# A change to a kernel

A Trainium2 kernel in raw Bass. Each change is traced through the code before it is run; then its result is given, and at the end why.

## The inputs

From the reference program:

~~~python
kernel_name = 'mk_sandwich_d1_jaxref_r4_c8e2fa'
_drawn_inputs = setup_inputs
def setup_inputs(seed: int=0):
    np.random.seed(seed)
    _w = jnp.asarray
    def _L0_attn_setup():
        import jax, jax.numpy as jnp
        import numpy as np
        B, N, D = (2, 512, 256)
        H = 16
        HD = D // H
        ROPE_BASE = 10000.0
        def _rotate_half(t):
            t = t.reshape(*t.shape[:-1], -1, 2)
            x1, x2 = (t[..., 0], t[..., 1])
            return jnp.stack((-x2, x1), axis=-1).reshape(*t.shape[:-2], -1)
        def _apply_rope(t, cos, sin):
            return t * cos + _rotate_half(t) * sin
        key = jax.random.key(seed)
        ks = jax.random.split(key, 5)
        s = 0.02
        return {'x': jax.random.normal(ks[0], (B, N, D), dtype=jnp.float32), 'qkv_w': jax.random.normal(ks[1], (3 * D, D), dtype=jnp.float32) * s, 'qkv_b': jax.random.normal(ks[2], (3 * D,), dtype=jnp.float32) * s, 'proj_w': jax.random.normal(ks[3], (D, D), dtype=jnp.float32) * s, 'proj_b': jax.random.normal(ks[4], (D,), dtype=jnp.float32) * s}
    _L0_attn_in = _L0_attn_setup()
    def _L0_ffn_setup():
        import jax, jax.numpy as jnp
        import numpy as np
        D_MODEL, D_FF, RANK = (256, 1024, 64)
        B, S = (4, 1024)
        key = jax.random.key(seed)
        ks = jax.random.split(key, 7)
        return {'x': jax.random.normal(ks[0], (B, S, D_MODEL), dtype=jnp.float32), 'U1': jax.random.normal(ks[1], (D_MODEL, RANK), dtype=jnp.float32) * 0.02, 'V1': jax.random.normal(ks[2], (RANK, D_FF), dtype=jnp.float32) * 0.02, 'b1': jnp.zeros((D_FF,), dtype=jnp.float32), 'U2': jax.random.normal(ks[3], (D_FF, RANK), dtype=jnp.float32) * 0.02, 'V2': jax.random.normal(ks[4], (RANK, D_MODEL), dtype=jnp.float32) * 0.02, 'b2': jnp.zeros((D_MODEL,), dtype=jnp.float32)}
    _L0_ffn_in = _L0_ffn_setup()
    _d = {'L0_attn_x': _L0_attn_in['x'], 'L0_attn_qkv_w': _L0_attn_in['qkv_w'], 'L0_attn_qkv_b': _L0_attn_in['qkv_b'], 'L0_attn_proj_w': _L0_attn_in['proj_w'], 'L0_attn_proj_b': _L0_attn_in['proj_b'], 'L0_ffn_U1': _L0_ffn_in['U1'], 'L0_ffn_V1': _L0_ffn_in['V1'], 'L0_ffn_b1': _L0_ffn_in['b1'], 'L0_ffn_U2': _L0_ffn_in['U2'], 'L0_ffn_V2': _L0_ffn_in['V2'], 'L0_ffn_b2': _L0_ffn_in['b2']}
    _x0 = _d['L0_attn_x']
    _d['L0_attn_x'] = jax.random.normal(jax.random.fold_in(jax.random.key(seed), 1), (8, 1024, 256), dtype=_x0.dtype)
    del _x0
    return _d
def setup_inputs(seed=0):
    import zlib
    import numpy as np
    out = dict(_drawn_inputs(seed))
    spreads = {'L0_ffn_b1': (0.0, 0.1), 'L0_ffn_b2': (0.0, 0.1)}
    factors = {'L0_ffn_U1': 3.368, 'L0_ffn_V1': 3.797}
    for name, (base, spread) in spreads.items():
        noise = np.random.default_rng([zlib.crc32(name.encode()), seed]).standard_normal(out[name].shape)
        drawn = base * np.exp(spread * noise) if base else spread * noise
        out[name] = jnp.asarray(drawn.astype(out[name].dtype))
    for name, factor in factors.items():
        out[name] = (out[name] * factor).astype(out[name].dtype)
    return out
~~~

## The kernel

This version passes the check below. Parts that the changes do not touch are left out, as marked.

~~~python
import numpy as np
import concourse.bass as bass
from concourse import mybir
from contextlib import ExitStack
class Sig:
    def __init__(self, handle):
        self.h, self.n = handle, 0
    def now(self):
        return self, self.n
class Line:
    def __init__(self):
        self.steps, self.seen = [], {}
    def wait(self, *events):
        for e in events:
            if e is None:
                continue
            sig, value = e
            if value > self.seen.get(id(sig), 0):
                self.seen[id(sig)] = value
                self.steps.append((None, sig, value))
    def do(self, fn, sig=None, inc=1):
        self.steps.append((fn, sig, inc))
        if sig is None:
            return None
        sig.n += inc
        return sig, sig.n
    def run(self, eng):
        for fn, sig, value in self.steps:
            if fn is None:
                eng.wait_ge(sig.h, value)
            else:
                ins = fn(eng)
                if sig is not None:
                    ins.then_inc(sig.h, value)
def block_kernel(nc, x, w_qkv, b_qk, b_v, w_proj, b_proj, u1, v1, b1, u2, v2, b2,
                 tab_cos, tab_sin, tri, eye, out):
    fp32, bf16, fp32r = mybir.dt.float32, mybir.dt.bfloat16, mybir.dt.float32r
    ALU, ACT, AX = mybir.AluOpType, mybir.ActivationFunctionType, mybir.AxisListType
    NB, NT, D, FF, RK = 8, 1024, 256, 1024, 64
    NG = 4 * NB
    TERMS_Q, TERMS_K = (0, 0, 0, 1, 1, 2), (0, 1, 2, 0, 1, 0)
    EPS = 1e-5
    SLOTS = 12
    LAG = 3
    LEAD = 15
    LOAD = 21
    WIDTHS = [(0, 0), (0, 1), (0, 2), (0, 3)] + [(1, j) for j in range(8)]
# ... lines 48 to 53 stand in the diff
    mid_rows = mid.rearrange("(c t p) d -> c p t d", p=128, t=4)
    out_rows = out.rearrange("b (c t p) d -> (b c) p t d", p=128, t=4)
    with ExitStack() as ctx:
        used = []
        def sem(name):
            used.append(Sig(ctx.enter_context(nc.semaphore(name))))
            return used[-1]
        with ExitStack() as mem:
            def sb(name, shape, dt=fp32):
                return mem.enter_context(nc.sbuf_tensor(name, shape, dt))
            XH = sb("XH", [128, 4, D])
            XT = sb("XT", [128, 2, NT])
            EO = sb("EO", [128, 4, 512])
            TA = sb("TA", [128, 2, 512])
            TB = sb("TB", [128, 2, 512])
            PARTS = sb("PARTS", [128, 3, 4, 512], bf16)
            WQ = sb("WQ", [128, 2, 768])
            COS = sb("COS", [128, NT])
            SIN = sb("SIN", [128, NT])
            X = [sb("X0", [128, 8, D]), None, sb("X2", [128, 8, D])]
            QK = [None] * 3
            for i in (2, 0, 1):
                QK[i] = sb(f"QK{i}", [99, 2, 4, NT], bf16)
            PB = [sb(f"PB{i}", [128, 4, 512]) for i in range(4)]
            V = [sb(f"V{i}", [128, 8, 16, 17]) for i in range(2)]
            BQ = sb("BQ", [128, 4])
            BQS = sb("BQS", [128, 4])
            BV = sb("BV", [128, 2])
            BVW = sb("BVW", [128, 2, 128])
            TRI = sb("TRI", [128, 512])
# ... lines 84 to 89 left out
            M = [sb(f"M{i}", [128, 4, 8]) for i in range(2)]
            MB = [sb(f"MB{i}", [128, 4, 4]) for i in range(2)]
            NR = sb("NR", [128, 32])
            NS = [sb(f"NS{i}", [128, 96], bf16) for i in range(2)]
            NSROW = [sb(f"NSROW{i}", [96, 128], bf16) for i in range(2)]
            X[1] = sb("X1", [128, 8, D])
            OT = [sb(f"OT{i}", [128, 512]) for i in range(1)]
            AT = sb("AT", [128, 8, D])
            ATT = sb("ATT", [128, 2, 512])
            YS = [sb(f"Y{i}", [128, 4, D]) for i in range(2)]
            WP = sb("WP", [128, 2, D])
            BP = sb("BP", [128, D])
            IDF = sb("IDF", [128, 128])
            HALF = sb("HALF", [128, 4])
# ... lines 104 to 106 left out
        NP = NB
        def sb(name, shape, dt=fp32):
            return ctx.enter_context(nc.sbuf_tensor(name, shape, dt))
# ... lines 110 to 116 left out
        B2 = sb("F_B2", [128, D])
# ... lines 118 to 125 left out
        FXH = [sb(f"F_XH{i}", [128, 4, D]) for i in range(4)]
        V1S = FXH[3][:, :, :].rearrange("p a d -> p (a d)")
        X1 = [sb(f"F_X{i}", [128, 2, 4, D]) for i in range(3)]
        H = [sb("F_H0", [128, 2, 8, 512])]
        YF = [[sb(f"F_Y{n}{i}", [128, 8] + w) for n, w in (("ST", [6]), ("MV", [2]), ("VE", []), ("RS", []), ("NM", []))]
              for i in range(2)]
        H += [sb("F_H1", [128, 2, 8, 512])]
        X1 += [sb(f"F_X{i}", [128, 2, 4, D]) for i in (3, 4)]
        FQ = [sb(f"F_Q{i}", [128, 512]) for i in range(2)]
        FY = [sb(f"F_Y{i}", [128, 2, 4, D]) for i in range(2)]
        MX = [ctx.enter_context(nc.psum_tensor(f"MX{i}", [128, 512], fp32)) for i in range(3)]
        SS = [ctx.enter_context(nc.psum_tensor(f"SS{i}", [128, 512], fp32)) for i in range(3)]
        PV = ctx.enter_context(nc.psum_tensor("PV", [128, 512], fp32))
        MI = ctx.enter_context(nc.psum_tensor("MI", [128, 512], fp32))
        TP, PP, QP = MX
# ... lines 141 to 146 stand in the diff
        s_ln = sem("s_ln")
        s_pow = sem("s_pow")
        s_xh = sem("s_xhat")
        s_mi = sem("s_misc_pe")
# ... lines 151 to 159 stand in the diff
        s_mc = sem("s_max_chain")
        s_st = sem("s_score_pe")
        s_ex = sem("s_exp")
        s_sel = sem("s_select")
        s_pv = sem("s_pv")
        s_ot = sem("s_out_copy")
        s_y = sem("s_y")
        s_yn = sem("s_ynorm")
        s_pw2 = sem("s_pow2")
        s_res = sem("s_residual")
# ... lines 170 to 203 stand in the diff
                e1 = dve.do(lambda e, j=j: e.bn_stats(stat[:, j, :], src(j)), sig)
            return e1
        def deviation(stats, free, stat, mv, ve, rs, sig, s_pw):
            dve.wait(stats)
            for j in range(4):
                e1 = dve.do(lambda e, j=j: e.bn_aggr(mv[:, j, :], stat[:, j, :]), sig)
            dve.wait(e1)
            e2 = dve.do(lambda e: e.tensor_scalar(ve[:, :], mv[:, :, 1], EPS, None, ALU.add), sig)
            dve.wait(free)
            pool.wait(e2, free)
            return pool.do(lambda e: e.tensor_tensor(rs[:, :], ve[:, :], HALF[:, :], ALU.pow), s_pw)
        v_done = {}
        part_done = {}
        load_done = {}
        xt_free = {}
        def prep(b):
            xb = X[b % 3]
            cell = {}
# ... lines 222 to 228 stand in the diff
                    cell["pow"] = deviation(cell["st"], ev.get("xh"), ST, MV, VE, RS, s_ln, s_pow)
                def rows(j0):
                    def start():
                        if j0 == 0:
                            dve.wait(cell["pow"])
                            cell["nm"] = dve.do(lambda e: e.scalar_tensor_tensor(
                                out=NM[:, :], in0=MV[:, :, 0], scalar=-1.0, in1=RS[:, :],
                                op0=ALU.mult, op1=ALU.mult), s_ln)
                        act.wait(cell["nm"], cell.get("xh_free"))
                        for j in (j0, j0 + 1):
                            ev["xh"] = cell["xh"] = act.do(lambda e, j=j: e.activation(
                                XH[:, j, :], xb[:, 4 * c + j, :], ACT.Identity,
                                scale=RS[:, j:j + 1], bias=NM[:, j:j + 1]), s_xh)
                    return start, None
                return stats(0), stats(2), (start, None), rows(0), rows(2)
            def bank():
                n = cell["n"] = cell.get("n", -1) + 1 if b == 0 else 0
                where, key = [(ev, "misc")] + [(ev, ("ss", i)) for i in range(3)] + [(ev["mx"], i) for i in range(3)], n % 7
# ... lines 247 to 250 left out
                held = store[name] if name in (0, 1, 2) else store.get(name)
                return ([MI] + SS + MX)[key], held, freed
            def xt(c, k):
                def start():
                    m, free, _ = cell["bank"] = bank()
                    pe.wait(cell["xh"], free)
                    for j in range(4):
                        fn = (lambda e, j=j: e.transpose(m[:, 128 * j:128 * j + 128],
                                                         XH[:, j, 128 * k:128 * k + 128], IDF[:, :]))
                        cell["xh_free"] = pe.do(fn, s_mi if j == 3 else None)
                def finish():
                    act.wait(cell["xh_free"], v_done.get(b - 1))
                    m, _, freed = cell["bank"]
                    cell["xt", c] = freed(act.do(lambda e: e.activation(
                        XT[:, k, 512 * c:512 * c + 512], m[:, :], ACT.Copy), s_mia))
                return start, finish
# ... lines 267 to 273 stand in the diff
                            start=(k == 0), stop=(k == 1)))
                        cell["qk"] = pe.do(fn, s_mi if k == 1 else None)
                def finish():
                    act.wait(cell["qk"], ev.get(("eo", m // 2)))
                    m_, _, freed = cell["bank"]
                    cell["eo", m] = freed(act.do(lambda e: e.activation(
                        EO[:, m, :], m_[:, :], ACT.Identity, bias=BQS[:, m:m + 1],
                        scale=0.25 if m < 2 else 1.0), s_mia))
# ... lines 282 to 317 stand in the diff
                            lambda e: e.tensor_tensor(part(2), pair, part(1), ALU.subtract), sig)
                    else:
                        sp.wait(cell["c", p], load_done.get(4 * (b - 2) + 3), ev.get(("parts", p)))
                        for s in range(3):
                            for a in range(2):
                                dst = split[b % 2, s, p, :, 8 * a:8 * a + 8, 512 * c:512 * c + 512]
                                ev["parts", p] = part_done[b, p, c] = dma(
                                    dst.rearrange("h f t -> h f t"), PARTS[:, s, 2 * p + a, :], s_out[p])
                return start, None
            def values(j0):
                def start():
                    m_, free, _ = cell["bank"] = bank()
                    pe.wait(cell["xt", 0], cell["xt", 1], free)
                    for j in (j0, j0 + 1):
                        for k in range(2):
                            fn = (lambda e, j=j, k=k: e.matmul(
                                m_[:, 256 * (j - j0):256 * (j - j0) + 256], XT[:, k, 128 * j:128 * j + 128],
                                WQ[:, k, 512:768], start=(k == 0), stop=(k == 1)))
                            cell["v"] = pe.do(fn, s_mi if (j, k) == (j0 + 1, 1) else None)
                    if j0 == 6:
                        v_done[b] = cell["v"]
                def finish():
                    act.wait(cell["v"], ev.get(("pv", b - 2)))
                    m_, _, freed = cell["bank"]
                    ev["v", b] = freed(act.do(lambda e: e.activation(
                        V[b % 2][:, j0:j0 + 2, :, 0:16],
                        m_[:, :].rearrange("p (j h d) -> p j h d", j=2, h=16), ACT.Copy), s_mia))
                return start, finish
            def start_load():
                if b >= 2:
                    sp.wait(ev.get(("res", b - 3)))
                    dma(xb[:, :, :], x_rows[b], s_x[b % 3])
                cell["x"] = s_x[b % 3].now()
            load = (start_load, None)
            l0, l1 = ln(0), ln(1)
            at = [(0, 1, l0[0]), (0, 3, l0[1]), (1, 1, l0[2]), (3, 1, l0[3]), (4, 1, l0[4]), (5, 0, xt(0, 0)),
                  (4, 3, l1[0]), (5, 1, l1[1]), (5, 3, l1[2]), (6, 0, xt(0, 1)), (7, 1, l1[3]), (8, 1, l1[4])]
            for c in range(2):
                z = 17 * c
                at += [(z + 7, 0, qk(c, 0)), (z + 8, 0, qk(c, 1)), (z + 10, 0, qk(c, 2)), (z + 11, 0, qk(c, 3))]
                at += [(z + 9 + n, 1, rope(c, 0, n)) for n in range(3)]
                at += [(z + 13 + n, 1, rope(c, 1, n)) for n in range(3)]
                at += [(z + 13, 3, parts(c, 0, 0)), (z + 17, 3, parts(c, 1, 0)), (z + 16, 1, parts(c, 0, 1)),
                       (z + 18, 1, parts(c, 1, 1)), (z + 18, 3, parts(c, 0, 2)), (z + 19, 1, parts(c, 0, 3)),
                       (z + 20, 3, parts(c, 1, 2)), (z + 21, 1, parts(c, 1, 3)), (z + 21, 3, parts(c, 0, 4)),
# ... lines 363 to 394 stand in the diff
            acc = MB[g % 2][:, h, t - 4:t - 3] if part else M[g % 2][:, h, t:t + 1]
            if diag:
                ev["mx"][i] = max_ev[g] = dve.do(lambda e: e.tensor_tensor_reduce(
                    MX[i][:, 0:n], MX[i][:, 0:n], TRI[:, 512 - n:512], 1.0, -3.0e38, ALU.add, ALU.max, acc), s_mv)
            else:
                ev["mx"][i] = max_ev[g] = dve.do(lambda e: e.tensor_reduce(acc, MX[i][:, 0:n], AX.X, ALU.max), s_mv)
        def chain(g):
            m, mb, ns, row = M[g % 2], MB[g % 2], NS[g % 2], NSROW[g % 2]
            cell = {}
            flat = m[:, :, :].rearrange("p h t -> p (h t)")
            def start():
                dve.wait(max_ev[g], ev.get(("ns", g - 2)))
                e1 = dve.do(lambda e: e.tensor_tensor(m[:, :, 4:8], m[:, :, 4:8], mb[:, :, :], ALU.max), s_mc)
                dve.wait(e1)
                e1 = dve.do(lambda e: e.tensor_scalar(ns[:, 0:32], flat, -1.0, None, ALU.mult), s_mc)
                dve.wait(e1)
                e1 = ev["chain", g] = dve.do(lambda e: e.scalar_tensor_tensor(
                    out=NR[:, :], in0=flat, scalar=-1.0, in1=ns[:, 0:32], op0=ALU.mult, op1=ALU.subtract), s_mc)
# ... lines 413 to 415 left out
                cell["ns"] = dve.do(lambda e: e.tensor_tensor(ns[:, 64:96], NR[:, :], ns[:, 32:64], ALU.subtract), s_mc)
            def turn():
                pe.wait(cell["ns"], ev["misc"])
                cell["t"] = ev["ns", g] = pe.do(lambda e: e.transpose(
                    MI[0:96, 0:64].bitcast(bf16), ns[:, :], IDB[:, :]), s_mi)
            def finish():
                act.wait(cell["t"], shift_done.get(g - 2))
                ev["misc"] = e1 = act.do(lambda e: e.activation(row[:, :], MI[0:96, 0:64].bitcast(bf16), ACT.Copy), s_mia)
                sp.wait(e1, ev.get(("qk", g - 3)))
                for s in range(3):
                    shift_done[g] = dma(QK[g % 3][96 + s:97 + s, 0, :, :].rearrange("a h (t p) -> a (h t) p", p=128),
                                        row[32 * s:32 * s + 32, :], s_sh[g % 3])
            return (start, None), (turn, finish)
        st_count = [0]
        def score(g, s, h):
            c, j = WIDTHS[s]
            r, off = QK[g % 3], max(0, 128 * (j - 4 * c))
# ... lines 433 to 435 left out
            buf = PB[(SLOTS * g + s) % 4]
            pe.wait(shift_done[g], load_done[g], ev.get(("ss", i)))
# ... lines 438 to 440 left out
            if s == SLOTS - 1:
                ev["qk", g] = e1
            act.wait(e1, ev["pb"][(SLOTS * g + s) % 4])
# ... lines 444 to 452 left out
        def product(g, s):
# ... lines 454 to 456 left out
            k = (SLOTS * g + s) % 4
            buf, b = PB[k], g // 4
            pe.wait(ev["p", g, s], ev["v", b], ev.get("pvbank"), s_pv0.now())
# ... lines 460 to 464 left out
            if s == SLOTS - 1 and g % 4 == 3:
                ev["pv", b] = e1
            if j == 4 * c + 3:
# ... lines 468 to 470 left out
                act.wait(e1, ev.get(("ot", n - 1)))
                e2 = ev["pvbank"] = act.do(lambda e: e.activation(o[:, :], PV[:, :], ACT.Copy), s_ot)
                def start():
                    pe.wait(e2, ev["misc"])
                    for q in range(4):
                        ev["ot", n] = pe.do(lambda e, q=q: e.transpose(
                            MI[:, 128 * q:128 * q + 128], o[:, 128 * q:128 * q + 128], IDF[:, :]),
                            s_mi if q == 3 else None)
                def finish():
                    v4 = MI[:, :].rearrange("p (q h d) -> p q h d", q=4, h=4)
                    dve.wait(ev["ot", n], ev.get(("att", c)))
                    e3 = dve.do(lambda e: e.reciprocal(RC[:, :, :].unsqueeze(3), v4[:, :, :, 16:17]), s_y)
                    dve.wait(e3)
                    h0 = 64 * (g % 4)
                    ev["misc"] = ev["at", b, c] = dve.do(lambda e: e.tensor_tensor(
                        AT[:, 4 * c:4 * c + 4, h0:h0 + 64].rearrange("p q (h d) -> p q h d", h=4),
                        v4[:, :, :, 0:16], RC[:, :, :].unsqueeze(3).to_broadcast([128, 4, 4, 16]), ALU.mult), s_y)
                return start, finish
            return None
        def post(b, c):
            cell = {}
            Y = YS[c]
            ST2, MV2, VE2, RS2, NM2 = YSTAT[c]
            def turn(k):
                def start():
                    pe.wait(ev["at", b, c], ev["misc"])
                    for q in range(4):
                        cell["t"] = pe.do(lambda e, q=q: e.transpose(
                            MI[:, 128 * q:128 * q + 128], AT[:, 4 * c + q, 128 * k:128 * k + 128], IDF[:, :]),
                            s_mi if q == 3 else None)
                    ev["att", c] = cell["t"]
                def finish():
                    act.wait(cell["t"], ev.get("attfree"))
                    ev["misc"] = cell["att"] = act.do(lambda e: e.activation(ATT[:, k, :], MI[:, :], ACT.Copy), s_mia)
                return start, finish
            def proj(q0):
                def start():
                    pe.wait(cell["att"], ev["misc"])
# ... lines 509 to 515 left out
                def finish():
                    dve.wait(cell["p"], ev.get(("yfree", c)))
                    for q in (q0, q0 + 1):
                        ev["misc"] = cell["y"] = dve.do(lambda e, q=q: e.tensor_tensor(
                            Y[:, q, :], MI[:, 256 * (q - q0):256 * (q - q0) + 256], BP[:, :], ALU.add), s_y)
# ... lines 521 to 528 left out
            def rows(j0):
                def start():
                    if j0 == 0:
                        dve.wait(cell["pow"])
                        cell["nm"] = dve.do(lambda e: e.scalar_tensor_tensor(
                            out=NM2[:, :], in0=MV2[:, :, 0], scalar=-1.0, in1=RS2[:, :],
                            op0=ALU.mult, op1=ALU.mult), s_y)
                    act.wait(cell["nm"])
                    for j in (j0, j0 + 1):
                        ev["yn", c] = cell["y"] = act.do(lambda e, j=j: e.activation(
                            Y[:, j, :], Y[:, j, :], ACT.Identity,
                            scale=RS2[:, j:j + 1], bias=NM2[:, j:j + 1]), s_yn)
                return start, None
            def residual(j0):
                def start():
# ... lines 544 to 546 left out
                    if j0 == 2:
                        sp.wait(ev["res", b], ev.get(("yfree", c)))
# ... lines 549 to 555 left out
        f_w, f_c = sem("f_weights"), sem("f_consts")
        f_x = [sem(f"f_x{i}") for i in range(5)]
        f_ln, f_pow, f_xh, f_t, f_xt = sem("f_ln"), sem("f_pow"), sem("f_xhat"), sem("f_turn"), sem("f_xt")
        f_u1, f_r, f_s, f_v1, f_g = sem("f_u1"), sem("f_round"), sem("f_rest"), sem("f_v1"), sem("f_gelu")
        f_u2, f_q, f_v2, f_y, f_yn = sem("f_u2"), sem("f_q"), sem("f_v2"), sem("f_y"), sem("f_ynorm")
        f_p2, f_res, f_resv, f_ya = sem("f_pow2"), sem("f_residual"), sem("f_residual_dve"), sem("f_ynorm_act")
        f_o = [sem(f"f_out{i}") for i in range(2)]
        x_ev = {}
        def load_x(i):
            sp.wait(ev["mid", i, 0], ev["mid", i, 1])
# ... lines 566 to 569 left out
        def front(i, a):
# ... lines 571 to 573 left out
            def s0():
# ... lines 575 to 583 left out
                cell["pow"] = pool.do(lambda e: e.tensor_tensor(FRS[:, :], FVE[:, :], FHALF[:, 0:4], ALU.pow), f_pow)
            def s1():
# ... lines 586 to 589 left out
                dve.wait(e1, fe.get(("t", n - 4)))
# ... lines 591 to 593 left out
            def turn(k):
                def f():
                    pe.wait(cell["xh"], fe.get("xt"))
# ... lines 597 to 600 left out
                    act.wait(fe["t"], fe.get("u1"))
                    fe["xt"] = act.do(lambda e: e.activation(FXT[:, k, :], TP[:, :], ACT.Copy), f_xt)
                return f
            def s4():
                pe.wait(fe["xt"], fe.get("pp"))
# ... lines 606 to 609 left out
                dve.wait(fe["u1"], fe.get(("v1", n - 4)))
# ... lines 611 to 616 left out
        def up(i, a, f):
# ... lines 618 to 621 left out
            pe.wait(fe["p", n], fe.get(("g", m)))
# ... lines 623 to 625 left out
            act.wait(e1, fe.get(("u2", i - 2)))
            fe["g", m] = fe["h", i, f] = act.do(lambda e: e.activation(
                H[i % 2][:, a, f, :], GP[m][:, :], ACT.Gelu_apprx_tanh, bias=B1[:, f:f + 1]), f_g)
        def down(i, f):
            pe.wait(fe["h", i, f], fe.get("q"))
# ... lines 631 to 634 left out
            if f == 7:
                fe["u2", i] = e1
                act.wait(e1, fe.get(("v2", i - 2)))
                fe["q"] = fe["q", i] = act.do(lambda e: e.activation(FQ[i % 2][:, :], QP[:, :], ACT.Copy), f_q)
        def back(i):
# ... lines 640 to 643 left out
            def rows(j):
                def f():
                    pe.wait(fe["q", i], fe.get(("yp", j % 2)))
                    e1 = fe["v2", i] = pe.do(lambda e: e.matmul(
                        YP[j % 2][:, :], FQ[i % 2][:, 128 * j:128 * j + 128], V2[:, :], start=True, stop=True), f_v2)
                    dve.wait(e1, fe.get(("o", i - 2)))
                    e1 = fe["yp", j % 2] = dve.do(lambda e: e.tensor_tensor(
                        y[:, :, j, :], YP[j % 2][:, :].rearrange("p (a d) -> p a d", a=2),
                        B2[:, :].unsqueeze(1).to_broadcast([128, 2, D]), ALU.add), f_y)
                    dve.wait(e1)
                    for a in range(2):
                        cell["s"] = dve.do(lambda e, a=a: e.bn_stats(ST2[:, 4 * a + j, :], y[:, a, j, :]), f_yn)
                return f
            def spread(js):
                def f():
                    n = len(js)
                    def part(buf):
                        return buf[:, :].rearrange("p (a j) -> p a j", a=2)[:, :, js[0]:js[0] + n]
# ... lines 662 to 678 left out
            def norm(js, a):
                line = act if i == NP - 1 and a == 0 else dve
                adder = dve if i == NP - 1 and a == 0 else pool
                def f():
                    cell.pop("shifts", lambda: None)()
                    line.wait(cell["nm"])
# ... lines 685 to 699 left out
                    sp.wait(e3)
# ... lines 701 to 704 left out
            if i < NP - 1:
                js = halves[0]
                return [rows(0), rows(1), rows(2), rows(3), spread(js), norm(js, 0), norm(js, 1)]
            first, second = halves
            return [rows(0), rows(1), spread(first), rows(2), norm(first, 1), norm(first, 0), rows(3),
                    spread(second), norm(second, 1), norm(second, 0)]
        def forward():
            sp.wait(*before(1))
# ... lines 713 to 715 left out
            for a in range(2):
                dma(V1S[64 * a:64 * a + 64, :], v1, f_w)
            x_ev[0] = load_x(0)
            dma(FIDF[:, :], eye, f_w)
            for a in range(2):
                dma(U1[:, :, 64 * a:64 * a + 64], u1.rearrange("(k p) n -> p k n", p=128), f_w)
            dma(B1[:, :], b1, f_w)
            dma(U2[:, :, :], u2.rearrange("(f p) n -> p f n", p=128), f_w)
            dma(B2[:, :], b2.partition_broadcast(128), f_w)
            sp.wait(e_c)
            for a in range(2):
                e_w = dma(V2[64 * a:64 * a + 64, 256 * a:256 * a + 256], v2, f_w)
# ... lines 728 to 730 left out
            for line in (pe, dve, act, pool):
                line.wait(*before(1))
# ... lines 733 to 735 left out
            e1 = dve.do(lambda e: e.tensor_tensor(V1B[:, :], V1S[:, :], V1A[:, :].bitcast(fp32), ALU.subtract), f_c)
            for line in (pe, act, pool):
                line.wait(e_w, e1)
# ... lines 739 to 749 left out
            for line in (pe, act):
                line.wait(*before(1))
            nothing = [lambda: None]
            for i in range(NP):
                if i == 1:
                    for line in (pe, dve, act, pool, sp):
                        line.wait(*before(1))
                    x_ev[3] = load_x(3)
                    x_ev[4] = load_x(4)
                f = {a: fronts.get((i + 1, a), ([], nothing * 3))[1] for a in range(2)}
                n = [fronts.get(p, (nothing * 2, []))[0] for p in ((i + 2, 0), (i + 1, 1))]
# ... lines 761 to 778 left out
        per = 4 * SLOTS
        jobs, early = {}, {}
        def plan(t, h, unit):
            jobs.setdefault((t, h), []).append(unit)
        for b in range(NB):
            load, units = prep(b)
            if b < 2:
                load()
            else:
                early[per * (b - 1) - 24] = load
            if b == 0:
                first = [u for _, _, u in sorted(units, key=lambda u: u[:2])]
            else:
                for t, h, u in units:
                    plan(per * (b - 1) - 20 + t, h, u)
            for c in range(2):
                for t, h, u in post(b, c):
                    plan(t, h, u)
        pending = []
        def finish():
            while pending:
                f = pending.pop()
                if f:
                    f()
        def run(unit):
            finish()
            unit[0]()
            pending.append(unit[1])
# ... lines 807 to 813 stand in the diff
        def before(slots):
            return snaps[-1 - slots]
        for t in range(-20, last):
            if t == -20:
                for tt in sorted(k for k in loads if k < t):
                    load_group(loads.pop(tt))
            if t in early:
                early[t]()
            if t in loads:
                load_group(loads.pop(t))
            g, s = divmod(t, SLOTS)
            gm, sm = divmod(t + LEAD, SLOTS)
            gp, sp_ = divmod(t - LAG, SLOTS)
            busy, maxing, multiplying = 0 <= g < NG, 0 <= gm < NG, 0 <= gp < NG
            snaps.append([s.now() for s in signals])
            after = None
            for h in range(4):
# ... lines 831 to 840 left out
                if h == 1 and multiplying:
                    after = product(gp, sp_)
                    if after:
                        plan(t + 1, 2, after)
            if maxing and sm == SLOTS - 1:
                a, bb = chain(gm)
                a[0]()
                plan(t + 1, 2, bb)
        finish()
        assert not jobs
        for _ in forwards:
            pass
        sp.wait(s_mid[0].now(), s_mid[1].now(), f_o[0].now(), f_o[1].now())
        with nc.Block() as block:
            block.sync(sp.run)
# ... lines 856 to 859 left out
def kernel(**inputs):
# ... lines 861 to 864 left out
    H, HD, N = 16, 16, 1024
# ... lines 866 to 868 left out
    rows = pairs(w[0:256]) + pairs(w[256:512]) + [w[512:768]]
# ... lines 870 to 872 left out
    tri = np.zeros((128, 512), np.float32)
    tri[:, 384:] = np.where(np.arange(128)[None, :] > np.arange(128)[:, None], np.float32(-3.0e38), np.float32(0))
    given = {
        "x": a["L0_attn_x"],
        "w_qkv": np.concatenate(rows, 0).T,
        "b_qk": np.concatenate(cols, 1),
        "b_v": bias[512:768].reshape(2, 128).T,
        "w_proj": a["L0_attn_proj_w"].T,
# ... lines 881 to 887 left out
        "tab_cos": np.tile(np.cos(angle).T.astype(np.float32), (H, 1)),
        "tab_sin": np.tile(np.sin(angle).T.astype(np.float32), (H, 1)),
        "tri": tri,
        "eye": np.eye(128, dtype=np.float32),
    }
    arrays, args = {}, []
    for name, v in given.items():
        v = np.ascontiguousarray(v)
        arrays[name] = v
        args.append(nc.dram_tensor(name, v.shape, mybir.dt.from_np(v.dtype), kind="ExternalInput").ap())
# ... lines 898 to 901 left out
~~~

## The check

Each version is built for the chip and then run in the instruction-level simulator with its race detector on. The run must end, and the outputs must be finite and agree with the reference within bounds. A version can fail by a data race, a semaphore race, a deadlock, NaN or inf, wrong values, a read of memory that it has not written, or a refusal by the build. The simulator fills memory that was never written with NaN and refuses most reads of bytes that still belong to an earlier tile.

## Change 1, to the kernel above

~~~diff
--- before.py
+++ after.py
@@ -48,6 +48,7 @@
     MAXES = [(3, 0), (4, 0), (2, 0), (5, 0), (0, 0), (4, 1), (1, 0), (6, 0), (6, 1), (5, 1), (7, 0), (7, 1)]
     STEPS = {(358, 1), (373, 0)} | {(374 + n // 2, 2 * (n % 2)) for n in range(13)} | {
         (t, h) for t in range(386, 400) for h in range(4)}
+    FIRST = [(t, 0) for t in range(4)] + [m for m in MAXES if m[0] >= 4]
     split = nc.dram_tensor("split_parts", (2, 3, 2, 16, 16, NT), bf16, kind="Internal").ap()
     mid = nc.dram_tensor("block_mid", (NB * NT, D), fp32, kind="Internal").ap()
     x_rows = x.rearrange("b (t p) d -> b p t d", p=128)
@@ -141,6 +142,7 @@
         GP, YP = SS, [PV, MI]
         pe, dve, act, pool, sp = (Line() for _ in range(5))
         s_wt = sem("s_weights")
+        s_wq, s_tab, s_wp, s_x0, s_ones = sem("s_w_qkv"), sem("s_tables"), sem("s_w_proj"), sem("s_x_first"), sem("s_ones")
         s_x = [sem(f"s_x{i}") for i in range(3)]
         s_cst = sem("s_consts")
         s_pv0 = sem("s_pv_zero")
@@ -151,9 +153,10 @@
         s_mia = sem("s_misc_act")
         s_miv = sem("s_misc_dve")
         s_rope, s_rope0 = sem("s_rope"), sem("s_rope0")
-        s_cast = sem("s_cast")
+        s_cast, s_cast0 = sem("s_cast"), sem("s_cast0")
         s_out = [sem(f"s_parts{i}") for i in range(2)]
         s_ld = [sem(f"s_load{i}") for i in range(3)]
+        s_ld0 = sem("s_load_first")
         s_sh = [sem(f"s_shift{i}") for i in range(3)]
         s_mx = sem("s_max_pe")
         s_mv = sem("s_max_dve")
@@ -170,34 +173,31 @@
         s_mid = [sem(f"s_mid{i}") for i in range(2)]
         def dma(dst, src, sig):
             return sp.do(lambda e: e.dma_start(dst, src), sig, 16)
-        dma(X[0][:, :, :], x_rows[0], s_x[0])
-        for dst, src in ((IDF[:, :], eye), (WQ[:, :, :], w_qkv.rearrange("(k p) n -> p k n", p=128)),
-                         (BQ[:, :], b_qk), (COS[:, :], tab_cos), (SIN[:, :], tab_sin),
-                         (BV[:, :], b_v), (TRI[:, :], tri),
-                         (WP[:, :, :], w_proj.rearrange("(k p) n -> p k n", p=128)),
+        x_first = []
+        for dst, src in ((IDF[:, :], eye), (BQ[:, :], b_qk)):
+            ev_eye = dma(dst, src, s_wt)
+        x_first.append(dma(X[0][:, 0:4, :], x_rows[0][:, 0:4, :], s_x0))
+        ev_wq = dma(WQ[:, :, :], w_qkv.rearrange("(k p) n -> p k n", p=128), s_wq)
+        x_first.append(dma(X[0][:, 4:8, :], x_rows[0][:, 4:8, :], s_x[0]))
+        for dst, src in ((COS[:, :], tab_cos), (SIN[:, :], tab_sin)):
+            ev_tab = dma(dst, src, s_tab)
+        for dst, src in ((TRI[:, :], tri), (BV[:, :], b_v), (WP[:, :, :], w_proj.rearrange("(k p) n -> p k n", p=128)),
                          (BP[:, :], b_proj.partition_broadcast(128))):
-            ev_w = dma(dst, src, s_wt)
+            ev_w = dma(dst, src, s_wp)
         dma(X[1][:, :, :], x_rows[1], s_x[1])
-        dve.do(lambda e: e.memset(HALF[:, :], -0.5), s_cst)
+        ev_half = dve.do(lambda e: e.memset(HALF[:, :], -0.5), s_cst)
         for q in QK:
-            dve.do(lambda e, q=q: e.memset(q[96:99, 1, :, :], 1.0), s_cst)
+            ev_ones = pool.do(lambda e, q=q: e.memset(q[96:99, 1, :, :], 1.0), s_ones)
+        pool.wait(ev_half)
         for v in V:
             dve.do(lambda e, v=v: e.memset(v[:, :, :, 16:17], 1.0), s_cst)
         dve.do(lambda e: e.memset(PV[:, :], 0.0), s_pv0)
-        dve.wait(ev_w)
+        dve.wait(ev_eye)
         dve.do(lambda e: e.tensor_copy(IDB[:, :], IDF[:, :]), s_cst)
         dve.do(lambda e: e.tensor_scalar(BQS[:, 0:2], BQ[:, 0:2], 0.25, None, ALU.mult), s_cst)
-        dve.do(lambda e: e.tensor_copy(BQS[:, 2:4], BQ[:, 2:4]), s_cst)
-        e1 = dve.do(lambda e: e.tensor_copy(BVW[:, :, :], BV[:, :].unsqueeze(2).to_broadcast([128, 2, 128])), s_cst)
-        pe.wait(e1, ev_w)
-        for k in range(2):
-            e1 = pe.do(lambda e, k=k: e.matmul(MI[:, 0:D], BVW[:, k, :], WP[:, k, :],
-                                               start=(k == 0), stop=(k == 1)), s_mi if k else None)
-        dve.wait(e1)
-        dve.do(lambda e: e.tensor_tensor(BP[:, :], MI[:, 0:D], BP[:, :], ALU.add), s_cst)
-        ev_c = s_cst.now()
-        for line in (pe, act, pool, sp):
-            line.wait(ev_w, ev_c)
+        ev_c = dve.do(lambda e: e.tensor_copy(BQS[:, 2:4], BQ[:, 2:4]), s_cst)
+        act.wait(ev_c)
+        pe.wait(ev_eye, ev_c)
         ev = {"misc": None,  "mx": [None] * 3, "pb": [None] * 4, "pair": 0}
         def statistics(stat, src, sig, j0):
             for j in (j0, j0 + 1):
@@ -222,7 +222,7 @@
             def ln(c):
                 def stats(j0):
                     def start():
-                        dve.wait(cell["x"])
+                        dve.wait(x_first[c] if b == 0 else cell["x"])
                         cell["st"] = statistics(ST, lambda j: xb[:, 4 * c + j, :], s_ln, j0)
                     return start, None
                 def start():
@@ -267,7 +267,7 @@
             def qk(c, m):
                 def start():
                     m_, free, _ = cell["bank"] = bank()
-                    pe.wait(cell["xt", c], free)
+                    pe.wait(cell["xt", c], ev_wq, free)
                     for k in range(2):
                         fn = (lambda e, k=k: e.matmul(
                             m_[:, :], WQ[:, k, 128 * m:128 * m + 128], XT[:, k, 512 * c:512 * c + 512],
@@ -282,36 +282,47 @@
                 return start, finish
             def bc(tab, c):
                 return tab[:, 512 * c:512 * c + 512].unsqueeze(1).to_broadcast([128, 2, 512])
+            def helper(c, p):
+                if b == 0 and c != p:
+                    return pool, s_rope, (TA, TB)
+                if b == 0:
+                    return dve, s_rope0, [Y[:, :, :].rearrange("p a d -> p (a d)").rearrange("p (a t) -> p a t", a=2) for Y in YS]
+                return pool, s_rope, (TA, TB)
             def rope(c, p, n):
                 pair = EO[:, 2 * p:2 * p + 2, :]
-                line, sig = (dve, s_rope0) if b == 0 and p == 0 else (pool, s_rope)
+                line, sig, (ta, tb) = helper(c, p)
                 def start():
                     if n == 0:
-                        line.wait(cell["eo", 2 * p], cell["eo", 2 * p + 1], ev.get("rope"))
-                        cell["r"] = line.do(lambda e: e.tensor_tensor(TA[:, :, :], pair, bc(COS, c), ALU.mult), sig)
+                        line.wait(cell["eo", 2 * p], cell["eo", 2 * p + 1], ev.get(("rope", sig)), ev_tab)
+                        cell["r"] = line.do(lambda e: e.tensor_tensor(ta[:, :, :], pair, bc(COS, c), ALU.mult), sig)
                     elif n == 1:
-                        cell["r"] = line.do(lambda e: e.tensor_tensor(TB[:, :, :], pair, bc(SIN, c), ALU.mult), sig)
+                        cell["r"] = line.do(lambda e: e.tensor_tensor(tb[:, :, :], pair, bc(SIN, c), ALU.mult), sig)
                     elif n == 2:
                         line.wait(cell["r"])
-                        line.do(lambda e: e.tensor_tensor(EO[:, 2 * p, :], TA[:, 0, :], TB[:, 1, :], ALU.subtract), sig)
-                        ev["rope"] = cell["rr", p] = line.do(lambda e: e.tensor_tensor(
-                            EO[:, 2 * p + 1, :], TA[:, 1, :], TB[:, 0, :], ALU.add), sig)
+                        line.do(lambda e: e.tensor_tensor(EO[:, 2 * p, :], ta[:, 0, :], tb[:, 1, :], ALU.subtract), sig)
+                        ev["rope", sig] = cell["rr", p] = line.do(lambda e: e.tensor_tensor(
+                            EO[:, 2 * p + 1, :], ta[:, 1, :], tb[:, 0, :], ALU.add), sig)
                 return start, None
             def parts(c, p, n):
                 pair = EO[:, 2 * p:2 * p + 2, :]
                 def part(s):
                     return PARTS[:, s, 2 * p:2 * p + 2, :]
-                line, sig = (dve, s_rope0) if b == 0 and p == 0 else (pool, s_rope)
+                line, sig, _ = helper(c, p)
+                casts = act if b == 0 and line is pool else dve
+                def cast(dst):
+                    if casts is act:
+                        return act.do(lambda e: e.activation(dst, pair, ACT.Copy), s_cast0)
+                    return dve.do(lambda e: e.tensor_copy(dst, pair), s_cast)
                 def start():
                     if n == 0:
-                        dve.wait(cell["rr", p], ev.get(("parts", p)))
-                        cell["c", p] = dve.do(lambda e: e.tensor_copy(part(0), pair), s_cast)
+                        casts.wait(cell["rr", p], ev.get(("parts", p)))
+                        cell["c", p] = cast(part(0))
                     elif n == 1:
                         line.wait(cell["c", p])
                         cell["c", p] = line.do(lambda e: e.tensor_tensor(pair, pair, part(0), ALU.subtract), sig)
                     elif n == 2:
-                        dve.wait(cell["c", p])
-                        cell["c", p] = dve.do(lambda e: e.tensor_copy(part(1), pair), s_cast)
+                        casts.wait(cell["c", p])
+                        cell["c", p] = cast(part(1))
                     elif n == 3:
                         line.wait(cell["c", p])
                         ev["eo", p] = cell["c", p] = line.do(
@@ -363,32 +374,46 @@
                        (z + 23, 3, parts(c, 1, 4))]
             at += [(13, 0, xt(1, 0)), (14, 0, xt(1, 1))]
             at += [(30 + j, 0, values(j)) for j in (0, 2, 4, 6)]
+            if b == 0:
+                at = [(0, l0[0]), (1, l0[1]), (2, l0[2]), (3, l0[3]), (4, l0[4]), (5, xt(0, 0)), (6, xt(0, 1)),
+                      (7, l1[0]), (8, l1[1]), (9, l1[2]), (10, qk(0, 2)), (11, l1[3]), (12, qk(0, 3)), (13, l1[4]),
+                      (14, qk(0, 0)), (15, rope(0, 1, 0)), (16, rope(0, 1, 1)), (17, rope(0, 1, 2)), (18, qk(0, 1)),
+                      (19, xt(1, 0)), (20, rope(0, 0, 0)), (21, rope(0, 0, 1)), (22, rope(0, 0, 2)), (23, xt(1, 1)),
+                      (24, parts(0, 0, 0)), (25, parts(0, 0, 1)), (26, parts(0, 0, 2)), (27, parts(0, 0, 3)),
+                      (28, parts(0, 0, 4)), (29, parts(0, 1, 0)), (30, parts(0, 1, 1)), (31, parts(0, 1, 2)),
+                      (32, parts(0, 1, 3)), (33, parts(0, 1, 4)), (34, (lambda: load_group(0, 0), None)),
+                      (35, qk(1, 0)), (36, qk(1, 1)), (37, values(0)), (38, qk(1, 2)), (39, qk(1, 3)),
+                      (40, rope(1, 0, 0)), (41, rope(1, 0, 1)), (42, rope(1, 0, 2)), (43, values(2)),
+                      (44, rope(1, 1, 0)), (45, rope(1, 1, 1)), (46, rope(1, 1, 2)),
+                      (47, parts(1, 1, 0)), (48, parts(1, 1, 1)), (49, parts(1, 1, 2)), (50, parts(1, 1, 3)),
+                      (51, parts(1, 1, 4)), (52, values(4)), (53, parts(1, 0, 0)), (54, parts(1, 0, 1)),
+                      (55, parts(1, 0, 2)), (56, parts(1, 0, 3)), (57, parts(1, 0, 4)), (58, values(6)),
+                      (59, (lambda: load_group(0, 1), None))]
+                return load[0], [(n, 0, u) for n, u in at]
             return load[0], at
-        def load_group(g):
+        def load_group(g, c=None):
             b, slot = g // 4, g % 3
             h0 = 4 * (g % 4)
-            sp.wait(*(part_done[b, p, c] for p in range(2) for c in range(2)), ev.get(("qk", g - 3)))
+            cs = range(2) if c is None else (c,)
+            span = slice(0, NT) if c is None else slice(512 * c, 512 * c + 512)
+            sp.wait(*(part_done[b, p, i] for p in range(2) for i in cs), ev.get(("qk", g - 3)))
             r = QK[slot]
-            def rows(which, row, s0, n, same):
-                src = split[b % 2, s0, which, h0:h0 + 4, :, :].rearrange("h f t -> f h t")
-                for i in range(n):
-                    if not same:
-                        src = split[b % 2, s0 + i, which, h0:h0 + 4, :, :].rearrange("h f t -> f h t")
-                    dma(r[row + 16 * i:row + 16 * i + 16, which, :, :], src, s_ld[slot])
+            sig = s_ld0 if c == 0 else s_ld[slot]
             for t in range(6):
-                rows(0, 16 * t, TERMS_Q[t], 1, True)
-                rows(1, 16 * t, TERMS_K[t], 1, True)
-            load_done[g] = s_ld[slot].now()
+                for which, terms in ((0, TERMS_Q), (1, TERMS_K)):
+                    src = split[b % 2, terms[t], which, h0:h0 + 4, :, span].rearrange("h f t -> f h t")
+                    dma(r[16 * t:16 * t + 16, which, :, span], src, sig)
+            load_done[g, c] = load_done[g] = sig.now()
         max_ev = {}
         shift_done = {}
         def max_piece(g, s, h):
-            t, part = MAXES[s]
+            t, part = (MAXES if g else FIRST)[s]
             r = QK[g % 3]
             i = (48 * g + 4 * s + h) % 3
             k0 = 512 * part if t >= 4 else 0
             n = 512 if (t >= 4 and part == 0) else 128 * (t % 4 + 1)
             diag = t < 4 or part == 1
-            pe.wait(load_done[g], ev["mx"][i])
+            pe.wait(load_done[g, 0] if g == 0 and t < 4 else load_done[g], ev["mx"][i])
             e1 = pe.do(lambda e: e.matmul(MX[i][:, 0:n], r[0:96, 0, h, 128 * t:128 * t + 128],
                                           r[0:96, 1, h, k0:k0 + n], start=True, stop=True), s_mx)
             dve.wait(e1, ev.get(("chain", g - 2)))
@@ -807,7 +832,20 @@
         for u in first:
             run(u)
         finish()
-        loads = {SLOTS * g - LOAD: g for g in range(NG)}
+        pe.wait(ev_ones)
+        dve.wait(ev_w)
+        ev_bvw = dve.do(lambda e: e.tensor_copy(BVW[:, :, :], BV[:, :].unsqueeze(2).to_broadcast([128, 2, 128])), s_cst)
+        def fold():
+            pe.wait(ev_bvw, ev_w, ev["misc"])
+            for k in range(2):
+                fold_done[0] = pe.do(lambda e, k=k: e.matmul(MI[:, 0:D], BVW[:, k, :], WP[:, k, :],
+                                                             start=(k == 0), stop=(k == 1)), s_mi if k else None)
+        def folded():
+            dve.wait(fold_done[0])
+            ev["misc"] = dve.do(lambda e: e.tensor_tensor(BP[:, :], MI[:, 0:D], BP[:, :], ALU.add), s_cst)
+        fold_done = [None]
+        plan(20, 2, (fold, folded))
+        loads = {SLOTS * g - LOAD: g for g in range(1, NG)}
         last = max(t for t, _ in jobs) + 1
         snaps, forwards = [], forward()
         end = SLOTS * NG
~~~

### Trace

1. The hunks in order.
- `FIRST`: new max order for group 0, tiles 0 to 3 first.
- New semaphores `s_wq, s_tab, s_wp, s_x0, s_ones, s_cast0, s_ld0`.
- Prologue: DMAs regrouped, `X[0]` loaded in halves, QK ones memsets move to `pool`. The `BVW`/`BP` fold and the wait of `pe, act, pool, sp` on `ev_w, ev_c` go.
- `stats`: batch 0 waits `x_first[c]`.
- `qk`: waits `ev_wq`.
- `helper`, `rope`, `parts`: batch 0 uses `dve` with `YS` as scratch when c == p, otherwise `pool` with `TA, TB` and `act` casts; key `("rope", sig)`.
- New `at` order for batch 0, with `load_group(0, 0)` and `load_group(0, 1)`.
- `load_group`: column `span`, `s_ld0` for c == 0, two keys in `load_done`.
- `max_piece`: `FIRST`, and `load_done[g, 0]` for t < 4.
- After the first units: `pe.wait(ev_ones)`, `dve.wait(ev_w)`, fold at (20, 2), `loads` from g = 1.

2. Can a prologue DMA wait be met by a partial count? Group totals: `s_wt` 2 × 16 = 32 = `ev_eye`, `s_tab` 32 = `ev_tab`, `s_wp` 64 = `ev_w`, `s_x0` 16, `s_wq` 16, `s_x[0]` 16 for the second half. The Trainium skill, "DMA: Bandwidth & Descriptors", warns that a shared semaphore can be filled by another DMA's early increments; every wait here asks for its group's total. The next DMA on `s_x[0]` is batch 3's, behind `sp.wait(ev.get(("res", b - 3)))`.

3. What replaces the removed wait on `ev_w, ev_c`? Reader by reader:
- `IDF`, `IDB` on `pe`: `pe.wait(ev_eye, ev_c)`. `s_cst` counts HALF 1, V ones 2 and 3, IDB 4, BQS 5 and 6, so `ev_c` = 6, which also covers the V ones read in `product`.
- `BQS` on `act`: `act.wait(ev_c)`.
- `HALF` on `pool`: `pool.wait(ev_half)`.
- `WQ`: `qk(0, 2)` at unit 10 waits `ev_wq`; `values(0)` at 37 is later on `pe`.
- `COS`, `SIN`: n == 0 waits `ev_tab`, n == 1 follows on the same line.
- `TRI`, `BV`: `dve.wait(ev_w)` stands before the t loop that issues `max_piece`.
- `X[0][:, 0:4]` on `act`: `cell["nm"]` comes from `dve` after `x_first[0]`.
- `QK[..][96:99, 1]`: `ev_ones` = 3 on `s_ones`, waited by `pe` before the t loop. All three memsets write the same partitions of different tensors; the loads write rows 0:96 and the shift DMA writes index 0, so the bytes are disjoint.

4. Is scratch shared between engines in `rope`? Batch 0 gives (0,1) to `pool` at units 15 to 17, (0,0) to `dve` at 20 to 22, (1,0) to `pool` at 40 to 42, (1,1) to `dve` at 44 to 46. No two triples interleave, so the single `cell["r"]` always belongs to the right line. `pool` alone touches `TA, TB`, with `ev.get(("rope", s_rope))` waited before each reuse, batch 1 included. `dve` uses `YS[0]`, `YS[1]`, each 4 × 256 = 1024 floats viewed as [128, 2, 512], written at n = 0, 1 before the reads at n = 2. Unit 44 waits `("rope", s_rope0)` from unit 22.

5. Does `post` overwrite `YS` while the scratch is read? The first write is `Y[:, q, :]` on `dve`. The last scratch read, unit 46, raises `s_rope0`, and unit 47 has `casts.wait(cell["rr", 1])` on `dve` for that very value. The reads are finished by then.

6. The `parts` chains. `cell["c", p]` is keyed by p and each stage waits for the one before. For (0,1): `act` casts on `s_cast0` (1, 2), `pool` subtracts. `activation(dst, pair, ACT.Copy)` is SBUF fp32 to SBUF bf16, legal on ScalarE. Overwrites of `PARTS` at units 47 and 53 wait `ev["parts", p]`, with `s_out[p]` = 6 × 16 = 96 from units 33 and 28. Overwrites of `EO`: `qk(1, 0)` finishes at 36 behind `ev["eo", 0]` from 27; `qk(1, 2)` finishes at 39 behind `ev["eo", 1]` from 32. The first batch 1 cast on `dve` waits `("parts", 0)` = 192.

7. Are keys set before use, given that a finish runs at the start of the next unit? `qk(0, 3)` starts at 12 and finishes at 13, before rope at 15. `qk(0, 1)` finishes at 19, before 20. `xt(1, 1)` finishes at 24, before 35 and 37. `ev_tab` and `load_group` are defined when the units run. The 17 bank units rotate n % 7; n = 7 is `xt(1, 1)` on `MI`, n = 14 is `values(2)`. The `freed` helper is in lines left out and unchanged.

8. Can `act` and `pool` wait in a cycle? `act` at 29 waits `cell["rr", 1]`, recorded at 17; `pool` at 30 waits that cast. `Line.wait` only takes events already recorded, so every wait points to an earlier instruction in trace order and no cycle forms. All engines' first waits point to DMAs that `sp` issues unconditionally.

9. The split load of group 0. Unit 34 waits `part_done[0, p, 0]` (96 each) and raises `s_ld0` to 12 × 16 = 192, reading `split` columns 0:512; units 51 and 57 write columns 512:1024. Unit 59 waits 192 on both `s_out` and raises `s_ld[0]` to 192. After 59, `load_done[0]` names only `s_ld[0]`. Can a reader of columns 0:512 skip `s_ld0`? With LEAD = 15 the first `max_piece` is g = 0, s = 0 at t = −15, with `FIRST[0]` = (0, 0), so `pe` waits `load_done[0, 0]` = `s_ld0` 192. Later pieces and `score` are behind that wait on the same queue. For t < 4 the query columns end at 128·3 + 128 = 512 and n is at most 512. `FIRST` holds 4 + 8 = 12 entries, the same set as `MAXES`. Rewrites of `split[0]` in batch 2 wait `load_done[3]`, and group 3's load waited `ev["qk", 0]`, which lies behind both halves. For g ≥ 1 the key `(g, None)` is unused; group 1 loads at t = −9.

10. The fold at (20, 2). `fold` waits `ev_bvw, ev_w, ev["misc"]` before writing `MI[:, 0:D]`; `run` finishes the pending unit first, so `ev["misc"]` is the last reader. `folded` waits `fold_done[0]` and sets `ev["misc"]`, which the next `MI` writer waits for. Could `chain` or `product` write `MI` between fold and folded? Both `turn` and `after` go through `plan`, hence through `run`. `start=(k == 0)` clears the bank's bits, as the Trainium skill, "PSUM — Partial Sum Buffer", requires of a group's first matmul. The new `s_cst` values 7 and 8 come from `dve` alone.

11. Is `BP` final before `proj` reads it? `post(0, c)` needs `ev["at", 0, c]` after group 3, whose first half ends at s = 3, t = 36 + 3 + 3 = 42, after t = 20. The reader is on `dve`, the writer's engine. Its `finish` waits `cell["p"]`, a `pe` matmul that follows a `pe` wait on the `ev["misc"]` set by `folded`, so the add has completed. The schedule times of `post` are in lines left out.

12. Weighing. No SBUF tensor is added, seven semaphores are. Every removed wait has a replacement, and no wait is met by a partial count. The riskiest new access is the read of `QK[0]` columns 0:512 while `load_done[0]` names only the second half; `pe.wait(load_done[g, 0] if g == 0 and t < 4 else load_done[g], ...)` closes it at the first piece. The remaining risk lies in the `dma` with three-dimensional sliced spans and in lines left out. The version should pass.

Verdict before the run: it passes the check (chance of passing: 80 in 100).

### Result

The version failed with a data race.

~~~text
RaceCondition: Serialization hazard (Pool instruction with Q7 core 0 writing SBUF partitions 96-111 then Pool instruction with Q7 core 6 writing SBUF partitions 96-111): the earlier instruction is Pool instruction #7 and engine Pool is only synchronized with Pool instructions through #4 when the current instruction issues; two Q7 cores both reading, or both writing, the same 16 SBUF partitions at the same time can corrupt data and hang the Pool engine (seen on trn2 hardware). Make the Pool engine wait for the earlier instruction's completion before it issues the current one.
Earlier instruction:
I-20965 :  PL Memset out=[dt.bfloat16@QK2_set+790528:[[8192, 3], [1, 4096]]] mode=Const constant=16256  update:S[s_ones]++1
Current instruction:
I-20968 :  PL TensorTensor wait:S[s_ln]>=9 out=[dt.float32@RS_set:[[4, 128], [1, 4]]] in=[dt.float32@VE_set:[[4, 128], [1, 4]], dt.float32@HALF_set:[[4, 128], [1, 4]]] op=AluOpType.pow  update:S[s_pow]++1
~~~

## Trying a fix

The change moves the `QK` ones memsets from `dve` to `pool`. Their output `q[96:99, 1, :, :]` starts at partition 96, and Q7 cores are counted from the operand's start partition, so core 0 writes there. The earlier instruction, Pool #7, is the last memset, on `QK2`. The current one is the first `pow`, into `RS`: over 128 partitions, core 6 serves 96-111. Its `s_ln` >= 9 counts four `bn_stats`, four `bn_aggr` and the `VE` add, all on `dve`; `pool.wait(ev_half)` names `dve` too. Nothing makes `pool` wait for `s_ones`; only `pe` does, and Pool is known complete through #4. Step 3's disjoint bytes do not settle this. Pool must wait for `ev_ones` = 3 before any 128-partition work; the existing `pool.wait` precedes it all.

~~~diff
--- before.py
+++ after.py
@@ -189,5 +189,5 @@
         for q in QK:
             ev_ones = pool.do(lambda e, q=q: e.memset(q[96:99, 1, :, :], 1.0), s_ones)
-        pool.wait(ev_half)
+        pool.wait(ev_half, ev_ones)
         for v in V:
             dve.do(lambda e, v=v: e.memset(v[:, :, :, 16:17], 1.0), s_cst)
~~~

With `s_ones` >= 3 waited by `pool`, all three memsets are complete before the first `pow`. The memsets need no wait between themselves, since core 0 serves partitions 96-98 in each. The other printed `pool` operands of the attention part start at partition 0. No semaphore or tile is added, and the memsets wait for nothing, so no cycle arises. The remaining risk is a second fault behind this one, likely in the split load, the fold or left-out lines. Chance of passing: 84 in 100.

The patched version passed the check.

The pass confirms that the missing wait on `s_ones` was the reported fault and that no second one fails this check; the patched version was not run on a chip. The patch cures the fault: Pool issues nothing after the fills until all three are complete. The change's fills stay on `pool`. Given up is any overlap of the last fill with the first `ALU.pow`. Whether Pool instructions in the left-out lines form such a pair with each other cannot be read here; only the pass speaks for them.

## Why change 1 failed

The deciding rule comes from the message: two Q7 cores must not both read, or both write, the same 16 partitions at once, even in different tensors. The Trainium skill, "GPSIMD Engine Reference", says consecutive Pool instructions are no barrier between cores. Before the change `dve` ran these fills, so Pool had no such pair. The message reports possible corruption and hangs on trn2; no chip run is shown.

The trace in hindsight. Step 3 closed the fill with "All three memsets write the same partitions of different tensors ... so the bytes are disjoint". It checked the reader on `pe` and the DMA writers, and assumed that disjoint bytes suffice on Pool. It also looked at the `HALF` that the next Pool instruction reads, but no step set the fills against that instruction's other cores. A three-partition write at 96 followed by a 128-partition write was reason to ask which cores serve each.

Step 7 miscounts: batch 0 has 16 bank units (4 `xt`, 8 `qk`, 4 `values`), not 17, and n = 14 is `values(4)`. Step 8 is false in "All engines' first waits point to DMAs": `pool` first waits `ev_half` and `act` waits `ev_c`, both from `dve`. Step 12 says "Every removed wait has a replacement", but step 3 names none for `sp`, which also lost its wait on `ev_w, ev_c`; the message does not concern that wait, and the patched version passes without it. Step 12 also calls the read of `QK[0]` the riskiest new access, while the failing pair is the `QK2` fill and the pow on Pool. The trace named no fault.

To carry over. When operands of two Pool compute instructions start at different SBUF partitions, ask whether different Q7 cores both read, or both write, the same 16 partitions. If they do, check that Pool waits, directly or through an event that another engine raises after it, for the earlier instruction's completion before it issues the later one. Different tensors, or a wait by the consumer engine alone, do not give that order.
